# Causal attention and ReLU feed-forward block with conditioned norms and gates

A Trainium2 kernel in raw Bass, and a series of changes to it. Each change is traced through the code, then its result is given.

The kernel runs two batches of 2048 tokens in four chunks of 512. Attention is cut into rounds of one chunk and one head group, and each round into units of four heads. `make_plan` builds one list of steps per section (an intro, a body, and a last body for the last batch), `fit` reorders the middle part with a timing model, and every engine walks that same list and emits its own share of each step. The Tensor engine forms scores in three PSUM banks, the Scalar engine writes `Exp` results into a ring of three slots of `probs`, and Pool masks diagonal units, subtracts weight and projection parts and computes gates. Semaphores whose counts are tallied from the lists order the engines; `probs` and `relu` also hold raw weights or gate scratch during the intro.

## The inputs

The reference program's inputs, by name, type and shape:

~~~text
L0_attn_x: float32 [2, 2048, 256]
L0_attn_wq: float32 [256, 256]
L0_attn_wk: float32 [64, 256]
L0_attn_wv: float32 [64, 256]
L0_attn_wo: float32 [256, 256]
L0_ffn_W1: float32 [256, 1024]
L0_ffn_b1: float32 [1024]
L0_ffn_W2: float32 [1024, 256]
L0_ffn_b2: float32 [256]
L0_c: float32 [2, 256]
L0_wmod: float32 [256, 1536]
~~~

## The kernel

This version passes the check below. Parts that the changes do not touch are left out, as marked.

~~~python
from contextlib import ExitStack
import numpy as np
import concourse.bass as bass
from concourse import mybir
F32 = mybir.dt.float32
F32R = mybir.dt.float32r
BF16 = mybir.dt.bfloat16
ACT = mybir.ActivationFunctionType
ALU = mybir.AluOpType
AX_X = mybir.AxisListType.X
B, S, D = 2, 2048, 256
HEADS, GROUPS, HD = 16, 4, 16
GH = HEADS // GROUPS
INTER = 1024
EPS = 1e-5
SCALE = float(HD) ** -0.5
P = 128
CHUNK = 512
CT = CHUNK // P
CHUNKS = S // CHUNK
TILES = S // P
DH = D // P
MT = INTER // P
HALF_HEADS = HEADS // DH
Q_PARTS = (0, 0, 0, 1, 1, 2)
K_PARTS = (0, 1, 2, 0, 1, 0)
ROWS = len(Q_PARTS) * HD
SHIFT_ROWS = ROWS + 2
VW = 32
RING = 3
BEGUN = 1
DMA = 16
NEG = -3.0e38
BANKS = 8
MISC = 7
SCORE_BANKS = (0, 1, 2)
MAX_BANKS = (3, 4, 5)
OUT_BANK = 6
SPLIT = ("q", "kv", "up")
PIECES = {"q": DH, "kv": DH, "wo": 2, "up": DH, "down": MT}
LEAD = 2.8
AHEAD = CHUNKS - 2
SCALES = 6
LEAD_0 = 3.5
FIRST_PROJECT = 7.5
STACK_DMA = 2500
PROBS = 3
VALUES = 1.9
XN = 1
def columns(c, j):
    return CHUNK - max(0, j - CT * c) * P
def te_time(step):
    if step[0] == "scores":
        return columns(step[1], step[3])
    if step[0] == "values":
        return 4 * columns(step[1], step[3])
    if step[0] == "fill":
        return (3 if step[1] in SPLIT else 4) * CHUNK if step[1] in PIECES else 2 * CHUNK
    return 0
def ve_time(step):
    _, c, _, _, i, k = step
    return CHUNK + 64 if k < c else (i + 1) * P + 64
WINDOW = 16
HOP = 150
ROW_DMA = 2300
class Model:
    def __init__(self):
        self.pe = self.act = self.dve = self.pool = 0.0
        self.done = {("row", 0, 0): ROW_DMA}
        self.exps, self.frees, self.scored = [], [], {}
        self.bank = 0.0
    def get(self, *key):
        return self.done.get(key, float("inf"))
    def ready(self, step):
        kind = step[0]
        if kind == "scores":
            _, c, g, j, h = step
            u = self.number[(c, g, j)]
            when = [self.exps[-RING] + HOP] if len(self.exps) >= RING else [0]
            if u >= PROBS:
                when.append(0 if ("values", self.units[u - PROBS]) in self.done else float("inf"))
            if j == h == 0:
                when.append(self.get("row", c, g))
            return max(when)
        if kind == "values":
            _, c, g, j = step
            when = [self.get("probs", c, g, j)]
            if j == 0 and (c, g) != (0, 0):
                when.append(self.get("o", GROUPS * c + g - 1))
            if j == 0 and c:
                when.append(self.get("v", c))
            if j == CT * (c + 1) - 1 and (c, g) != (0, 0):
                when.append(self.get("oT", GROUPS * c + g - 1))
            return max(when)
        if kind == "max":
            _, c, g, m, i, k = step
            when = [self.frees[-RING] + HOP] if len(self.frees) >= RING else [0]
# ... lines 98 to 131 left out
    def on_act(self, width, ready):
        self.act = max(self.act, ready + HOP) + 52 + 0.83 * width
        return self.act
    def on_dve(self, width, ready):
        self.dve = max(self.dve, ready + HOP) + 65 + 1.04 * width
        return self.dve
    def take(self, step):
# ... lines 139 to 164 left out
            self.pe = max(self.pe, ready) + 60
            self.frees.append(self.on_dve(P, self.pe))
            self.done[("row", *step[1:])] = self.dve + ROW_DMA
        elif kind in ("ln1", "ln2"):
            self.on_dve(D, ready)
            if step[2] == CT - 1:
                self.done[("rstd", kind[2], step[1])] = self.on_dve(400, self.dve) + 1500
        elif kind in ("xn1", "xn2"):
            self.done[("xn", kind[2], step[1])] = self.on_act(D, ready) + HOP
            if step[2] < CT - 1:
                del self.done[("xn", kind[2], step[1])]
        elif kind == "middle":
            _, what, c, n = step
            mid = self.on_act(CHUNK, ready)
            self.pool = max(self.pool, mid + HOP) + 1225
            self.done[("stack", c, n if what == "q" else DH)] = self.pool + STACK_DMA
        elif kind == "fill":
            _, what, c, n, piece = step
            if what in SPLIT:
                cost = 650
            else:
                cost = 860 if what in PIECES else 560
            self.pe = max(self.pe, ready) + cost
            if not ends(step):
                return
            if what in ("xT", "hT"):
                self.bank = self.on_act(CHUNK, self.pe)
                self.done[("h", what, c, n)] = self.on_dve(CHUNK, self.on_act(CHUNK, self.act)) + HOP
            elif what in ("q", "kv"):
                if what == "kv":
                    self.done[("vT", c)] = self.on_act(CHUNK, self.pe) + HOP
# ... lines 196 to 203 left out
            else:
                self.bank = self.done[(what, c, n)] = self.on_dve(CHUNK, self.pe)
def fit(plan):
    model, fitted = Model(), []
    model.units = [s[1:] for s in plan if s[0] == "values"]
    model.number = {u: n for n, u in enumerate(model.units)}
    stream = {"scores": 0, "values": 1, "max": 2, "negmax": 2, "maxrows": 2}
    queues = [[], [], [], []]
    for place, step in enumerate(plan):
        queues[stream.get(step[0], 3)].append((place, step))
    for q in queues:
        q.reverse()
    while any(queues):
        first = min(q[-1][0] for q in queues if q)
        _, _, q = min((max(model.ready(q[-1][1]), model.pe), q[-1][0], n) for n, q in enumerate(queues)
                      if q and q[-1][0] <= first + WINDOW)
        fitted.append(queues[q].pop()[1])
        model.take(fitted[-1])
    return fitted
def make_plan():
    def fill(what, c, count):
        return [("fill", what, c, n, p) for n in range(count) for p in range(PIECES.get(what, 1))]
    def maxima(c, g):
        return [("max", c, g, m, i, k) for m in range(GH) for i in range(CT) for k in range(c + 1)]
    def project(c):
        steps = fill("kv", c, 1) + fill("q", c, 1) + [("middle", "kv", c, 0)]
        return steps + fill("q", c, DH)[DH:] + [("middle", "q", c, 0)] + fill("v", c, 1) + [("middle", "q", c, 1)]
    def stats(kind, c):
        return [(kind, c, i) for i in range(CT)]
    rounds = [(c, g) for c in range(CHUNKS) for g in range(GROUPS)]
# ... lines 234 to 236 left out
    placed = []
    def spread(steps, begin, end):
        for n, step in enumerate(steps):
            placed.append((begin + (n + 0.5) * (end - begin) / len(steps), len(placed), step))
    for u, (c, g, j) in enumerate(units):
        for h in range(GH):
            placed.append((u + h / GH, len(placed), ("scores", c, g, j, h)))
        placed.append((u + VALUES, len(placed), ("values", c, g, j)))
    for n, (c, g) in enumerate(rounds):
        begin, end = start[(c, g)], start[(c, g)] + CT * (c + 1)
        pieces = []
        if n:
            pc, pg = rounds[n - 1]
            pieces += [("fill", "oT", pc, pg, 0)]
        if c + 1 < CHUNKS:
            if g == 0:
                for i in range(CT):
                    placed.append((begin + i / CT, len(placed), ("ln1", c + 1, i)))
                    placed.append((begin + XN + i / CT, len(placed), ("xn1", c + 1, i)))
                pieces += fill("xT", c + 1, DH)
                if c == 0:
                    spread(pieces + project(c + 1), begin + XN + 1, FIRST_PROJECT)
                    pieces = []
            elif g == 1 and c:
                pieces += project(c + 1)
        if c:
            before = c - 1
            if g == 0:
                pieces += fill("ctxT", before, DH) + fill("wo", before, CT // 2)
            elif g == 1:
                for i in range(CT):
                    placed.append((begin + i / CT, len(placed), ("ln2", before, i)))
                    placed.append((begin + XN + i / CT, len(placed), ("xn2", before, i)))
                pieces += fill("hT", before, DH) + fill("up", before, MT)[:MT // 2]
            elif g == 2:
                pieces += fill("up", before, MT)[MT // 2:]
            else:
                pieces += fill("down", before, CT // 2)[:2 * MT if c + 1 < CHUNKS else MT]
        spread(pieces, begin + 1.3, end)
    due = {r: start[r] - (LEAD if r > (1, 0) else LEAD_0) for r in rounds[1:]}
    for r in rounds[1:]:
        placed.append((due[r], len(placed), ("negmax", *r)))
        placed.append((due[r] + 0.9, len(placed), ("maxrows", *r)))
    base = sorted(placed)
    middle, begin = [], 0
    for r in rounds[1:]:
        stop = next(n for n, (_, _, s) in enumerate(base) if s == ("negmax", *r))
        window = [s for _, _, s in base[begin:stop]]
        steps = maxima(*r)
        room = sum(te_time(s) for s in window)
        load = sum(ve_time(s) for s in steps)
        spent = asked = 0.0
        for s in window:
            while steps and (asked + ve_time(steps[0]) / 2) / load <= spent / room:
                asked += ve_time(steps[0])
                middle.append(steps.pop(0))
            middle.append(s)
            spent += te_time(s)
        middle += steps
        begin = stop
    middle += [s for _, _, s in base[begin:]]
    for n in range(SCALES):
        placed_scale = 1 + 2.3 * n
        spot = next(k for k, s in enumerate(middle) if s[0] == "scores" and unit_of[s[1:4]] >= placed_scale)
        middle.insert(spot, ("scale", n))
    middle = [("load", c) for c in range(AHEAD, CHUNKS)] + [("load_back",), ("shifts", 1)] + fit(middle)
    end = CHUNKS - 1
    maxima_0 = maxima(0, 0)
    loads = [("load", c) for c in range(AHEAD)]
    rows = [("negmax", 0, 0), ("maxrows", 0, 0)]
    intro = loads[:1] + stats("ln1", 0) + [("split", "qkv")] + fill("mod", 0, 1) + [("shifts", 0)] + stats("xn1", 0)
    intro += fill("xT", 0, DH) + loads[1:] + project(0) + fill("mod", 0, 2)[1:] + fill("gate", 0, B)
    intro += [("gates",), ("split", "up")] + maxima_0 + rows
    turn = {}
    for ahead_too in (True, False):
        def ahead(steps):
            return steps if ahead_too else []
        up, down = fill("up", end, MT), fill("down", end, CT // 2)
        kept = fill("down", end - 1, CT // 2)[MT:]
        steps = ahead(loads + stats("ln1", 0) + [("shifts", 0)]) + [("fill", "oT", *rounds[-1], 0)]
        steps += ahead(stats("xn1", 0) + kept) + fill("ctxT", end, DH) + ahead(fill("xT", 0, DH))
        steps += fill("wo", end, CT // 2) + stats("ln2", end) + (project(0) if ahead_too else kept)
        steps += stats("xn2", end) + fill("hT", end, DH)
        maxes = ahead(maxima_0)
        for n, piece in enumerate(up):
            steps.append(piece)
            steps += maxes[n:n + 1]
        steps += ahead(rows) + down
        turn[ahead_too] = steps
    return intro, middle + turn[True], middle + turn[False]
def ends(step):
    return step[0] == "fill" and step[4] == PIECES.get(step[1], 1) - 1
class Tally:
    def __init__(self, sections, count, base=0, chosen=None):
        self.base, self.upto, total = base, [], []
        for sec, steps in enumerate(sections):
            upto, sum_ = {}, 0
            for step in steps:
                sum_ += count(step) if count else step in chosen[sec]
                upto[step] = sum_
            self.upto.append(upto)
            total.append(sum_)
        self.intro, self.body = total[0], total[1]
    def value(self, sec, b, k):
        if sec == INTRO:
            return self.base + k
        return b * self.body + (self.intro + self.base + k)
    def before(self, sec, b):
        return self.value(sec, b, 0)
    def at(self, sec, b, step, plus=0):
        return self.value(sec, b, self.upto[sec][step] + plus)
INTRO, BODY, LAST = range(3)
GATE_STEPS = 5
def banks(sections):
    found, ring = [], (MISC,) + SCORE_BANKS
    for steps in sections:
        units = [n for n, s in enumerate(steps) if s[0] == "values"]
        here, turn = {}, 0
        for n, step in enumerate(steps):
            if step[0] == "fill" and step[:4] not in here:
                beside = units and n < units[-1]
                here[step[:4]] = MISC if beside else ring[turn % len(ring)]
                turn += not beside
        found.append(here)
    return found
def adaln_block(nc, x, w_q, w_kv, w_o, w_up, b_up, w_down, b_down, cond, w_mod, out):
# ... lines 363 to 367 left out
    def steps(kind, *rest):
        return lambda s: s[:1 + len(rest)] == (kind, *rest)
    def tally(select, by=1, base=0):
        return Tally(sections, lambda s: by if select(s) else 0, base)
    def last_tile(s, *kinds):
        return s[0] in kinds and s[2] == CT - 1
    def splits(s):
        return ends(s) and s[1] in ("q", "kv")
    def column(s):
        return s[3] if s[1] == "q" else DH
# ... lines 378 to 403 left out
    with ExitStack() as ctx:
        def sb(name, shape, dt=F32):
            return ctx.enter_context(nc.sbuf_tensor(name, shape, dt))
        def sem(name):
            return ctx.enter_context(nc.semaphore(name))
        psum = ctx.enter_context(nc.psum_tensor("psum", [P, BANKS, CHUNK], F32))
# ... lines 410 to 443 left out
        k_stack = sb("k_stack", [P, GROUPS, S], BF16)
        values = sb("values", [P, TILES, GROUPS, VW])
        scratch = sb("scratch", [P, RING, CHUNK], BF16)
        row_max = sb("row_max", [P, GH, CT, CHUNKS])
        neg_max = sb("neg_max", [P, GH, CT])
        neg_parts = sb("neg_parts", [P, 2, GH, CT], BF16)
        neg_rows = sb("neg_rows", [2 * GH * CT, P], BF16)
        probs = sb("probs", [P, PROBS, GH, CHUNK])
        o_sb = sb("o_sb", [P, CHUNK])
        inv_sum = sb("inv_sum", [P, CT, GH])
        ctx_tok = sb("ctx_tok", [P, CT, GROUPS, GH * HD])
        ctxT = sb("ctxT", [P, DH, CHUNK])
        relu = sb("relu", [P, MT, CHUNK])
        wmod = relu[:, 0:6, :].rearrange("p m n -> p (m n)").rearrange("p (k n) -> p k n", k=DH)
        gate_sign, gate_abs = relu[:, 0:B, :], relu[:, B:2 * B, :]
        wup_raw = probs[:, PROBS - 1].rearrange("p h n -> p (h n)").rearrange("p (k n) -> p k n", k=DH)
        wq_raw = probs[:, 0, 0].rearrange("p (k n) -> p k n", k=DH)
        wkv_raw = probs[:, 0, 1, 0:DH * P].rearrange("p (k n) -> p k n", k=DH)
        s_cond = sem("cond_loaded")
        s_wmod = [sem(f"wmod_loaded{n}") for n in range(2)]
        s_raw = {which: sem(f"w_{which}_loaded") for which in ("qkv", "up")}
        s_wback = sem("w_back_loaded")
        s_x = [sem(f"x_loaded{c}") for c in range(CHUNKS)]
        s_stack = [sem(f"stack_loaded{n}") for n in range(DH + 1)]
        s_negrow = sem("neg_rows_in_stack")
        s_out = [sem(f"out_stored{c}") for c in range(CHUNKS)]
        s_fill = sem("fill_ready")
        s_drained = [sem(f"bank_drained{n}") for n in range(BANKS)]
        s_max_ready = sem("max_scores_ready")
        s_max_free = sem("max_scores_free")
        s_neg = sem("neg_max_steps")
        s_scores = sem("scores_ready")
        s_exp = sem("exp_done")
# ... lines 477 to 499 left out
        s_mid = sem("mid_part_ready")
        s_lo = sem("low_part_ready")
        s_vT = sem("vT_ready")
        s_apart = sem("waits_standing_alone")
        s_inv = sem("inv_sum_ready")
        def unit_columns(c, j):
            return max(0, j - CT * c) * P
        def slices(m, n=P):
            return slice(m * n, (m + 1) * n)
        def fill_end(what, c, n):
            return ("fill", what, c, n, PIECES.get(what, 1) - 1)
        def shape_oT(bank):
            return psum[:, bank, :].rearrange("p (i m v) -> p i m v", i=CT, m=GH)
        def batch_of(sec, b, step):
            ahead = step[0] == "shifts" and step[1] == 0 or step[0] == "ln1" and step[1] == 0 \
                or step[0] == "load" and step[1] < AHEAD
            return b + 1 if sec == BODY and ahead else b
        def ring_wait(eng, semaphore, tally, sec, b, n):
            eng.wait_ge(semaphore, tally.value(sec, b, max(n + 1, RING)))
        def wait_drained(eng, sec, b, what, c, n):
            bank = bank_in[sec][("fill", what, c, n)]
            eng.wait_ge(s_drained[bank], drains[bank].at(sec, b, fill_end(what, c, n)))
        def wait_filled(eng, sec, b, step):
            eng.wait_ge(s_fill, fills.at(sec, b, step))
        def wait_apart(eng, semaphore, value):
            eng.wait_ge(semaphore, value)
            eng.sem_inc(s_apart, 1)
        def split_weights(which):
            return [(wkv, wkv_raw, w_kv), (wq, wq_raw, w_q)] if which == "qkv" else [(wup, wup_raw, w_up)]
        block = ctx.enter_context(nc.Block())
        @block.sync
        def _(sp):
# ... lines 532 to 535 left out
            def emit(sec, b):
                for step in sections[sec]:
                    kind = step[0]
                    if kind == "load_back":
                        sp.wait_ge(s_fill, fills.before(sec, b))
                        sp.dma_start(wo_g[:], w_o.rearrange("(k p) n -> p k n", p=P)).then_inc(s_wback, DMA)
                        sp.dma_start(bdown_g[:], b_down.partition_broadcast(P)).then_inc(s_wback, DMA)
# ... lines 543 to 572 left out
                    elif ends(step) and step[1] == "down":
                        _, _, c, n, _ = step
                        wait_drained(sp, sec, b, "down", c, n)
                        sp.dma_start(out[bass.ds(b, 1), slices(2 * c + n, CHUNK // 2), :]
                                     .rearrange("a (t p) d -> p (a t) d", p=P),
# ... lines 578 to 584 left out
        @block.gpsimd
        def _(pool):
            nc.gpsimd.memset(ident[:], 0.0).then_inc(s_cleared, 1)
            nc.gpsimd.memset(ident_b[:], 0.0).then_inc(s_cleared, 1)
            nc.gpsimd.memset(causal[:], 0.0).then_inc(s_cleared, 1)
            nc.gpsimd.memset(mhalf[:], -0.5).then_inc(s_const, 1)
            nc.gpsimd.memset(mone[:], -1.0).then_inc(s_const, 1)
            pool.wait_ge(s_cleared, 3)
            for m in (ident, ident_b):
                nc.gpsimd.affine_select(out=m[:], in_=m[:], compare_op=ALU.not_equal, fill=1.0, base=0,
# ... lines 595 to 598 left out
            nc.gpsimd.memset(values[:], 1.0).then_inc(s_const, 1)
            pool.wait_ge(s_const, 7)
            pool.wait_ge(s_cexp, 1)
            nc.gpsimd.tensor_scalar(cnd_r[:], cnd_e[:], 1.0, None, ALU.add).then_inc(s_csteps, 1)
            pool.wait_ge(s_csteps, 1)
            nc.gpsimd.tensor_tensor(cnd_e[:], cnd_r[:], mone[:], ALU.pow).then_inc(s_csteps, 1)
            pool.wait_ge(s_csteps, 2)
            nc.gpsimd.tensor_tensor(silu[:], cnd[:], cnd_e[:], ALU.mult).then_inc(s_silu, 1)
            pool.wait_ge(s_silu, 1)
            nc.gpsimd.tensor_copy(silu_rep[:], silu[:].unsqueeze(3).to_broadcast([P, DH, B, P])).then_inc(s_rep, 1)
            def emit(sec, b):
                for step in sections[sec]:
                    kind = step[0]
                    if last_tile(step, "ln1", "ln2"):
                        pool.wait_ge(s_var, norms.at(sec, b, step))
                        nc.gpsimd.tensor_tensor(rstd[:], var_eps[:], mhalf[:], ALU.pow).then_inc(s_rstd, 1)
                        pool.wait_ge(s_rstd, rstds.at(sec, b, step, -1))
                        nc.gpsimd.tensor_tensor(shift[:], neg_mean[:], rstd[:], ALU.mult).then_inc(s_rstd, 1)
                    elif last_tile(step, "xn2"):
                        c = step[1]
                        pool.wait_ge(s_xn, xns.at(sec, b, step))
                        if c == 0:
                            pool.wait_ge(s_scaled, scaled.at(sec, b, ("scale", 1)))
                        nc.gpsimd.tensor_tensor(xs[:, c], xs[:, c],
                                                bdown_g[:].unsqueeze(1).to_broadcast([P, CT, D]),
                                                ALU.add).then_inc(s_bias, 1)
                    elif kind == "scale":
                        n = step[1]
                        if n == 0:
                            pool.wait_ge(s_gate, GATE_STEPS)
                            wait_apart(pool, s_wback, 3 * DMA * b + 3 * DMA)
                        ga, gb = (gate[:, bass.ds(b, 1), slices(k, D)] for k in range(2))
                        if n == 0:
# ... lines 632 to 641 left out
                    elif kind == "gates":
                        for n in range(B):
                            wait_drained(pool, sec, b, "gate", 0, n)
                        nc.gpsimd.tensor_scalar(gate_sign, gate[:], 0.0, 2.0, ALU.is_ge, ALU.mult).then_inc(s_gate, 1)
                        pool.wait_ge(s_gate, 1)
                        nc.gpsimd.tensor_scalar(gate_sign, gate_sign, -1.0, None, ALU.add).then_inc(s_gate, 1)
                        pool.wait_ge(s_gate, 2)
                        nc.gpsimd.tensor_tensor(gate_abs, gate_sign, gate[:], ALU.mult).then_inc(s_gate, 1)
                        pool.wait_ge(s_gate, 3)
                        nc.gpsimd.tensor_scalar(gate_abs, gate_abs, 0.25, None, ALU.max).then_inc(s_gate, 1)
                        pool.wait_ge(s_gate, 4)
                        nc.gpsimd.tensor_tensor(gate[:], gate_sign, gate_abs, ALU.mult).then_inc(s_gate, 1)
                    elif step == ("split", "up"):
                        pool.wait_ge(s_w_hi, 3)
                        nc.gpsimd.tensor_tensor(wup[1][:], wup_raw, wup[0][:].bitcast(F32), ALU.subtract).then_inc(s_w, 1)
                    elif kind == "middle":
                        n = column(step)
                        pool.wait_ge(s_mid, projections.at(sec, b, fill_end(*step[1:])))
                        nc.gpsimd.tensor_tensor(part[2][:, n, :], rest[:, n, :], part[1][:, n, :],
                                                ALU.subtract).then_inc(s_lo, 1)
                    elif kind == "scores" and step[1:4] in diagonal and step[4] % 2:
                        _, c, g, j, h = step
                        u, first = unit_no[(c, g, j)], unit_columns(c, j)
                        wait_apart(pool, s_exp, exps.at(sec, b, step))
                        p = probs[:, u % PROBS, h - 1:h + 1, first:first + P]
                        nc.gpsimd.affine_select(out=p, in_=p, compare_op=ALU.is_ge, fill=0.0, base=0,
# ... lines 668 to 674 left out
        def _(act):
            act.dma_start(cnd[:], cond.rearrange("(k p) b -> p k b", p=P)).then_inc(s_cond, DMA)
            for n, columns_ in enumerate((slice(0, 2 * D), slice(2 * D, 6 * D))):
                act.dma_start(wmod[:, :, columns_], w_mod.rearrange("(k p) n -> p k n", p=P)[:, :, columns_])\
                    .then_inc(s_wmod[n], DMA)
            act.sem_inc(s_exp, RING)
            act.wait_ge(s_cond, DMA)
            nc.scalar.activation(cnd_e[:], cnd[:], ACT.Exp, scale=-1.0).then_inc(s_cexp, 1)
            def split_high(sec, b, step, n):
                act.wait_ge(s_stack[n], stacks[n].at(sec, b, step, -DMA * len(Q_PARTS)))
                wait_filled(act, sec, b, step)
                bank = bank_in[sec][step[:4]]
                nc.scalar.activation(part[0][:, n, :], psum[:, bank, :], ACT.Copy).then_inc(s_hi, 1)
            def emit(sec, b):
                for step in sections[sec]:
                    kind = step[0]
                    if kind == "scores":
                        _, c, g, j, h = step
                        u, first = unit_no[(c, g, j)], unit_columns(c, j)
                        n = u * GH + h
                        if u == PROBS - 1 and h == 0:
                            act.wait_ge(s_w, 3)
                        act.wait_ge(s_scores, scores.at(sec, b, step))
                        nc.scalar.activation(probs[:, u % PROBS, h, first:], psum[:, SCORE_BANKS[n % RING], first:],
                                             ACT.Exp, scale=SCALE).then_inc(s_exp, 1)
                    elif kind in ("xn1", "xn2"):
                        _, c, i = step
                        if i == 0:
                            act.wait_ge(s_rstd, rstds.at(sec, b, ("ln" + kind[2], c, CT - 1)))
                            act.wait_ge(s_fill, fills.at(sec, b, step))
                        last = nc.scalar.activation(xn[:, i, :], xs[:, c, i, :], ACT.Identity,
                                                    scale=rstd[:, i:i + 1], bias=shift[:, i:i + 1])
                        if i == CT - 1:
                            last.then_inc(s_xn, 1)
                    elif kind == "values" and step[3] == CT * (step[1] + 1) - 1:
                        act.wait_ge(s_pv, rounds.at(sec, b, step))
                        nc.scalar.activation(o_sb[:], psum[:, OUT_BANK, :], ACT.Copy).then_inc(s_o, 1)
                    elif kind == "split":
                        act.wait_ge(s_raw[step[1]], 2 * DMA)
                        for parts, raw, _ in split_weights(step[1]):
                            nc.scalar.activation(parts[0][:], raw, ACT.Copy).then_inc(s_w_hi, 1)
                    elif kind == "middle":
                        wait_drained(act, sec, b, *step[1:])
                        n = column(step)
                        nc.scalar.activation(part[1][:, n, :], rest[:, n, :], ACT.Copy).then_inc(s_mid, 1)
# ... lines 720 to 724 left out
                    if what in ("xT", "hT"):
                        norm = ("xT", "hT").index(what)
                        if c == 0:
                            act.wait_ge(s_shifts[norm], shifted[norm].at(sec, b, ("shifts", norm)))
                        wait_filled(act, sec, b, step)
                        nc.scalar.activation(hT[:, n, :], src, ACT.Identity, scale=shifts[:, norm, DH + n:DH + n + 1],
                                             bias=shifts[:, norm, n:n + 1]).then_inc(done, 1)
                        wait_drained(act, sec, b, what, c, n)
                        nc.scalar.activation(h_parts[0][:, n, :], hT[:, n, :], ACT.Copy).then_inc(s_h_hi, 1)
                    elif what == "q":
                        split_high(sec, b, step, n)
                    elif what == "kv":
                        wait_filled(act, sec, b, step)
                        nc.scalar.activation(vT[:], psum[0:P // 2, bank, :], ACT.Copy).then_inc(s_vT, 1)
                        split_high(sec, b, step, DH)
                    elif what == "ctxT":
                        wait_filled(act, sec, b, step)
                        nc.scalar.activation(ctxT[:, n, :], src, ACT.Copy).then_inc(done, 1)
                    elif what == "gate":
                        wait_filled(act, sec, b, step)
                        nc.scalar.activation(gate[:, n], src, ACT.Copy).then_inc(done, 1)
                    elif what == "up":
                        wait_filled(act, sec, b, step)
                        nc.scalar.activation(relu[:, n, :], src, ACT.Relu, bias=bup[:, n:n + 1]).then_inc(done, 1)
            emit(INTRO, 0)
# ... lines 750 to 753 left out
        def _(dve):
# ... lines 755 to 757 left out
            def emit(sec, b):
                for step in sections[sec]:
# ... lines 760 to 791 left out
                    elif kind in ("ln1", "ln2"):
# ... lines 793 to 795 left out
                        else:
                            wait_drained(dve, sec, b, "wo", c, i // 2)
                        last = nc.vector.bn_stats(stats[:, i, :], xs[:, c, i, :])
                        if i == CT - 1:
# ... lines 800 to 807 left out
                    elif step == ("split", "qkv"):
                        for n, (parts, raw, _) in enumerate(split_weights("qkv")):
                            dve.wait_ge(s_w_hi, n + 1)
                            nc.vector.tensor_tensor(parts[1][:], raw, parts[0][:].bitcast(F32),
                                                    ALU.subtract).then_inc(s_w, 1)
                    elif kind == "shifts":
                        norm = step[1]
                        if sec == INTRO:
                            dve.wait_ge(s_mod, 2)
                        elif norm == 0:
                            wait_drained(dve, sec, b, "xT", CHUNKS - 1, DH - 1)
                        else:
                            bank = bank_in[BODY][("fill", "hT", CHUNKS - 1, DH - 1)]
                            dve.wait_ge(s_drained[bank], drains[bank].before(sec, b))
                        dve.sem_inc(s_apart, 1)
                        nc.vector.tensor_copy(shifts[:, norm, :].unsqueeze(2),
# ... lines 824 to 860 left out
                    elif what in ("wo", "down"):
                        if what == "down":
                            dve.wait_ge(s_bias, biases.at(sec, b, ("xn2", c, CT - 1)))
                        wait_filled(dve, sec, b, step)
                        to = xs[:, c, slices(n, 2), :]
# ... lines 866 to 872 left out
        def _(pe):
            pe.wait_ge(s_const, 7)
            def split_product(to, w, h, start, stop):
                nc.tensor.matmul(to, w[0], h[0], start=start, stop=False)
                nc.tensor.matmul(to, w[1], h[0], start=False, stop=False)
                return nc.tensor.matmul(to, w[0], h[1], start=False, stop=stop)
            def emit(sec, b):
                for step in sections[sec]:
                    kind = step[0]
                    if kind == "scores":
# ... lines 883 to 885 left out
                        if n == 0:
                            for bank in SCORE_BANKS:
                                pe.wait_ge(s_drained[bank], drains[bank].before(sec, b))
                        if j == 0 and h == 0:
                            pe.wait_ge(s_negrow, negrows.before(sec, b) if c == g == 0
                                       else negrows.at(sec, b, ("maxrows", c, g)))
                        ring_wait(pe, s_exp, scores, sec, b, n)
# ... lines 893 to 895 left out
                    elif kind == "values":
# ... lines 897 to 902 left out
                        elif u == 0:
                            pe.wait_ge(s_drained[MISC], drains[MISC].before(sec, b))
                        pe.wait_ge(s_exp, exps.at(sec, b, ("scores", c, g, j, GH - 1)))
                        if (c, g, j) in diagonal:
# ... lines 907 to 914 left out
                    elif kind == "max":
# ... lines 916 to 918 left out
                        if (m, i, k) == (0, 0, 0) and g in (0, GROUPS // DH):
                            half = g // (GROUPS // DH)
                            for what, n_, col in (("q", half, half), ("kv", 0, DH)):
                                pe.wait_ge(s_stack[col], stacks[col].before(sec, b) if c == 0 and g
                                           else stacks[col].at(sec, b, fill_end(what, c, n_)))
                        ring_wait(pe, s_max_free, maxes, sec, b, n)
# ... lines 925 to 957 left out
                    elif what in ("xT", "hT"):
                        pe.wait_ge(s_xn, xns.at(sec, b, ("xn1" if what == "xT" else "xn2", c, CT - 1)))
                        for i in range(CT):
                            last = nc.tensor.transpose(to[:, slices(i)], xn[:, i, slices(n)], ident[:])
# ... lines 962 to 1012 left out
def kernel(L0_attn_x, L0_attn_wq, L0_attn_wk, L0_attn_wv, L0_attn_wo, L0_ffn_W1, L0_ffn_b1, L0_ffn_W2, L0_ffn_b2,
# ... lines 1014 to 1016 left out
    def by_channel(w, heads):
        return w.reshape(heads, HD, D).transpose(1, 0, 2).reshape(heads * HD, D)
# ... lines 1019 to 1029 left out
    args = [nc.dram_tensor(name, a.shape, mybir.dt.from_np(a.dtype), kind="ExternalInput").ap()
            for name, a in arrays.items()]
    out = nc.dram_tensor("out", (B, S, D), F32, kind="ExternalOutput").ap()
# ... lines 1033 to 1036 left out
~~~

## The check

Each version is built for the chip and then run in the instruction-level simulator with its race detector on. The run must end, and the outputs must be finite and agree with the reference within bounds. A version can fail by a data race (a PSUM bank conflict among them), a semaphore race, a deadlock, NaN or inf, wrong values, a read of memory that it has not written, or a refusal by the build. The simulator fills memory that was never written with NaN and refuses most reads of bytes that still belong to an earlier tile.

## Change 1, to the kernel above

This one passes the check and is taken as given; some later changes start from it.

~~~diff
--- before.py
+++ after.py
@@ -39,11 +39,7 @@
 SPLIT = ("q", "kv", "up")
 PIECES = {"q": DH, "kv": DH, "wo": 2, "up": DH, "down": MT}
 LEAD = 2.8
-AHEAD = CHUNKS - 2
 SCALES = 6
-LEAD_0 = 3.5
-FIRST_PROJECT = 7.5
-STACK_DMA = 2500
 PROBS = 3
 VALUES = 1.9
 XN = 1
@@ -66,7 +62,7 @@
 class Model:
     def __init__(self):
         self.pe = self.act = self.dve = self.pool = 0.0
-        self.done = {("row", 0, 0): ROW_DMA}
+        self.done = {}
         self.exps, self.frees, self.scored = [], [], {}
         self.bank = 0.0
     def get(self, *key):
@@ -79,7 +75,7 @@
             when = [self.exps[-RING] + HOP] if len(self.exps) >= RING else [0]
             if u >= PROBS:
                 when.append(0 if ("values", self.units[u - PROBS]) in self.done else float("inf"))
-            if j == h == 0:
+            if j == h == 0 and (c, g) != (0, 0):
                 when.append(self.get("row", c, g))
             return max(when)
         if kind == "values":
@@ -177,7 +173,7 @@
             _, what, c, n = step
             mid = self.on_act(CHUNK, ready)
             self.pool = max(self.pool, mid + HOP) + 1225
-            self.done[("stack", c, n if what == "q" else DH)] = self.pool + STACK_DMA
+            self.done[("stack", c, n if what == "q" else DH)] = self.pool + ROW_DMA
         elif kind == "fill":
             _, what, c, n, piece = step
             if what in SPLIT:
@@ -254,10 +250,7 @@
                     placed.append((begin + i / CT, len(placed), ("ln1", c + 1, i)))
                     placed.append((begin + XN + i / CT, len(placed), ("xn1", c + 1, i)))
                 pieces += fill("xT", c + 1, DH)
-                if c == 0:
-                    spread(pieces + project(c + 1), begin + XN + 1, FIRST_PROJECT)
-                    pieces = []
-            elif g == 1 and c:
+            elif g == 1:
                 pieces += project(c + 1)
         if c:
             before = c - 1
@@ -271,9 +264,9 @@
             elif g == 2:
                 pieces += fill("up", before, MT)[MT // 2:]
             else:
-                pieces += fill("down", before, CT // 2)[:2 * MT if c + 1 < CHUNKS else MT]
+                pieces += fill("down", before, CT // 2)
         spread(pieces, begin + 1.3, end)
-    due = {r: start[r] - (LEAD if r > (1, 0) else LEAD_0) for r in rounds[1:]}
+    due = {r: start[r] - LEAD for r in rounds[1:]}
     for r in rounds[1:]:
         placed.append((due[r], len(placed), ("negmax", *r)))
         placed.append((due[r] + 0.9, len(placed), ("maxrows", *r)))
@@ -299,10 +292,10 @@
         placed_scale = 1 + 2.3 * n
         spot = next(k for k, s in enumerate(middle) if s[0] == "scores" and unit_of[s[1:4]] >= placed_scale)
         middle.insert(spot, ("scale", n))
-    middle = [("load", c) for c in range(AHEAD, CHUNKS)] + [("load_back",), ("shifts", 1)] + fit(middle)
+    middle = [("load", CHUNKS - 1), ("load_back",), ("shifts", 1)] + fit(middle)
     end = CHUNKS - 1
     maxima_0 = maxima(0, 0)
-    loads = [("load", c) for c in range(AHEAD)]
+    loads = [("load", c) for c in range(CHUNKS - 1)]
     rows = [("negmax", 0, 0), ("maxrows", 0, 0)]
     intro = loads[:1] + stats("ln1", 0) + [("split", "qkv")] + fill("mod", 0, 1) + [("shifts", 0)] + stats("xn1", 0)
     intro += fill("xT", 0, DH) + loads[1:] + project(0) + fill("mod", 0, 2)[1:] + fill("gate", 0, B)
@@ -312,11 +305,9 @@
         def ahead(steps):
             return steps if ahead_too else []
         up, down = fill("up", end, MT), fill("down", end, CT // 2)
-        kept = fill("down", end - 1, CT // 2)[MT:]
         steps = ahead(loads + stats("ln1", 0) + [("shifts", 0)]) + [("fill", "oT", *rounds[-1], 0)]
-        steps += ahead(stats("xn1", 0) + kept) + fill("ctxT", end, DH) + ahead(fill("xT", 0, DH))
-        steps += fill("wo", end, CT // 2) + stats("ln2", end) + (project(0) if ahead_too else kept)
-        steps += stats("xn2", end) + fill("hT", end, DH)
+        steps += ahead(stats("xn1", 0)) + fill("ctxT", end, DH) + ahead(fill("xT", 0, DH)) + fill("wo", end, CT // 2)
+        steps += stats("ln2", end) + ahead(project(0)) + stats("xn2", end) + fill("hT", end, DH)
         maxes = ahead(maxima_0)
         for n, piece in enumerate(up):
             steps.append(piece)
@@ -512,7 +503,7 @@
             return psum[:, bank, :].rearrange("p (i m v) -> p i m v", i=CT, m=GH)
         def batch_of(sec, b, step):
             ahead = step[0] == "shifts" and step[1] == 0 or step[0] == "ln1" and step[1] == 0 \
-                or step[0] == "load" and step[1] < AHEAD
+                or step[0] == "load" and step[1] < CHUNKS - 1
             return b + 1 if sec == BODY and ahead else b
         def ring_wait(eng, semaphore, tally, sec, b, n):
             eng.wait_ge(semaphore, tally.value(sec, b, max(n + 1, RING)))
@@ -692,8 +683,6 @@
                         _, c, g, j, h = step
                         u, first = unit_no[(c, g, j)], unit_columns(c, j)
                         n = u * GH + h
-                        if u == PROBS - 1 and h == 0:
-                            act.wait_ge(s_w, 3)
                         act.wait_ge(s_scores, scores.at(sec, b, step))
                         nc.scalar.activation(probs[:, u % PROBS, h, first:], psum[:, SCORE_BANKS[n % RING], first:],
                                              ACT.Exp, scale=SCALE).then_inc(s_exp, 1)
~~~

## Change 2, on top of change 1

~~~diff
--- before.py
+++ after.py
@@ -447,9 +447,9 @@
         relu = sb("relu", [P, MT, CHUNK])
         wmod = relu[:, 0:6, :].rearrange("p m n -> p (m n)").rearrange("p (k n) -> p k n", k=DH)
         gate_sign, gate_abs = relu[:, 0:B, :], relu[:, B:2 * B, :]
-        wup_raw = probs[:, PROBS - 1].rearrange("p h n -> p (h n)").rearrange("p (k n) -> p k n", k=DH)
-        wq_raw = probs[:, 0, 0].rearrange("p (k n) -> p k n", k=DH)
-        wkv_raw = probs[:, 0, 1, 0:DH * P].rearrange("p (k n) -> p k n", k=DH)
+        wup_raw = probs[:, 0].rearrange("p h n -> p (h n)").rearrange("p (k n) -> p k n", k=DH)
+        wq_raw = probs[:, 1, 0].rearrange("p (k n) -> p k n", k=DH)
+        wkv_raw = probs[:, 1, 1, 0:DH * P].rearrange("p (k n) -> p k n", k=DH)
         s_cond = sem("cond_loaded")
         s_wmod = [sem(f"wmod_loaded{n}") for n in range(2)]
         s_raw = {which: sem(f"w_{which}_loaded") for which in ("qkv", "up")}
~~~

The change moves the staging view `wup_raw` from `probs[:, PROBS - 1]` to `probs[:, 0]`, and `wq_raw` and `wkv_raw` from `probs[:, 0]` to `probs[:, 1]`. Two things are to be checked: whether the first `Exp` into `probs[:, 0]` is ordered after Pool's subtraction that reads `wup_raw`, and whether the first `Exp` into `probs[:, 1]` is ordered after the Vector engine's reads of `wq_raw` and `wkv_raw`.

`wup_raw` now fills all of `probs[:, 0]`: 2 × 1024 values per partition, the same as 4 × 512. Pool reads it at `("split", "up")`, behind the five gate instructions, and reports only through `.then_inc(s_w, 1)`, the third count of `s_w`. Unit 0 writes this slot, because `u % PROBS` is 0, and its first `scores` step is placed at 0, the head of the planned middle part.

The Scalar engine's `scores` branch waits for `s_scores` and nothing else. The Tensor engine's printed waits there are `s_drained`, `s_negrow` and the `s_exp` ring. Behind them stand the `max` steps and `s_stack`, whose Pool work is the `middle` steps of `project(0)`, listed before `("gates",)`. None of these leads to the third `s_w`, so `Exp` may overwrite weights that Pool is still subtracting.

For `probs[:, 1]`, the Scalar engine runs `wait_drained` at `("middle", "kv", 0, 0)`. Its own `kv` lines raise only `s_vT` and `s_hi`, and Pool cannot access PSUM, so that drain is the Vector engine's, queued after its `("split", "qkv")` reads. Slot 1 is ordered; slot 0 is a race.

Verdict: it fails with a data race.

Result: the version failed with a data race.

~~~text
RaceCondition: Single-core race (core 0)
WRITE(probs) without proper synchronization with prior op READ(probs) which is Pool instruction #29, but this WRITE is only synchronized with Pool instructions through #23.
Prior Instruction I-470 :  PL TensorTensor wait:S[weight_high_part_ready]>=3 out=[dt.float32r@wup1_set:[[2048, 128], [1, 2048]]] in=[dt.float32@probs_set:[[6144, 128], [1, 2048]], dt.float32@wup0_set:[[2048, 128], [1, 2048]]] op=AluOpType.subtract  update:S[weight_parts_ready]++1
Current Instruction I-1440 : ACT Activation wait:S[scores_ready]>=1 out=[dt.float32@probs_set:[[6144, 128], [1, 512]]] in=[dt.float32@psum_set:[[4096, 128], [1, 512]], 0, 0.25, 0] func=ActivationFunctionType.Exp  update:S[exp_done]++1
~~~

## Change 3, to the kernel above

This one passes the check and is taken as given; a later change starts from it.

~~~diff
--- before.py
+++ after.py
@@ -79,7 +79,7 @@
             when = [self.exps[-RING] + HOP] if len(self.exps) >= RING else [0]
             if u >= PROBS:
                 when.append(0 if ("values", self.units[u - PROBS]) in self.done else float("inf"))
-            if j == h == 0:
+            if j == h == 0 and (c, g) != (0, 0):
                 when.append(self.get("row", c, g))
             return max(when)
         if kind == "values":
@@ -177,7 +177,7 @@
             _, what, c, n = step
             mid = self.on_act(CHUNK, ready)
             self.pool = max(self.pool, mid + HOP) + 1225
-            self.done[("stack", c, n if what == "q" else DH)] = self.pool + STACK_DMA
+            self.done[("stack", c, n if what == "q" else DH)] = self.pool + ROW_DMA
         elif kind == "fill":
             _, what, c, n, piece = step
             if what in SPLIT:
@@ -254,10 +254,7 @@
                     placed.append((begin + i / CT, len(placed), ("ln1", c + 1, i)))
                     placed.append((begin + XN + i / CT, len(placed), ("xn1", c + 1, i)))
                 pieces += fill("xT", c + 1, DH)
-                if c == 0:
-                    spread(pieces + project(c + 1), begin + XN + 1, FIRST_PROJECT)
-                    pieces = []
-            elif g == 1 and c:
+            elif g == 1:
                 pieces += project(c + 1)
         if c:
             before = c - 1
~~~

## Change 4, on top of change 3

~~~diff
--- before.py
+++ after.py
@@ -41,9 +41,6 @@
 LEAD = 2.8
 AHEAD = CHUNKS - 2
 SCALES = 6
-LEAD_0 = 3.5
-FIRST_PROJECT = 7.5
-STACK_DMA = 2500
 PROBS = 3
 VALUES = 1.9
 XN = 1
@@ -66,7 +63,7 @@
 class Model:
     def __init__(self):
         self.pe = self.act = self.dve = self.pool = 0.0
-        self.done = {("row", 0, 0): ROW_DMA}
+        self.done = {}
         self.exps, self.frees, self.scored = [], [], {}
         self.bank = 0.0
     def get(self, *key):
@@ -270,7 +267,7 @@
             else:
                 pieces += fill("down", before, CT // 2)[:2 * MT if c + 1 < CHUNKS else MT]
         spread(pieces, begin + 1.3, end)
-    due = {r: start[r] - (LEAD if r > (1, 0) else LEAD_0) for r in rounds[1:]}
+    due = {r: start[r] - LEAD for r in rounds[1:]}
     for r in rounds[1:]:
         placed.append((due[r], len(placed), ("negmax", *r)))
         placed.append((due[r] + 0.9, len(placed), ("maxrows", *r)))
~~~

The change removes `LEAD_0`, `FIRST_PROJECT` and `STACK_DMA`, starts `Model.done` empty, and makes the `negmax` of every round after the first due `LEAD` before its start. Two things are to be checked: whether `fit` needs no `("row", 0, 0)` entry to order the first `scores` step, and whether `maxrows` of each early round still precedes on the Tensor engine the `scores` steps that wait for it on `s_negrow`.

The printed reader of a `"row"` key is the `scores` case of `Model.ready`. In the version it starts from, its test is `if j == h == 0 and (c, g) != (0, 0):`, so round (0, 0) is never looked up. The engine's own wait for that round is `negrows.before(sec, b)`, the count of rows issued in earlier sections: `rows` ends `intro`, and `ahead(rows)` stands in the body before. The entry orders nothing.

`maxrows` is placed at `due[r] + 0.9`, now start − 1.9, and the round's first `scores` at its start, so `maxrows` has the lower place. `max`, `negmax` and `maxrows` share stream 2 and pop in order. Until the row is recorded, `get` returns `inf` for that `scores` step. The head of stream 2 then has a lower place, passes `first + WINDOW` whenever `scores` does, and wins a tie of two infinite times by place.

So `maxrows` comes first in the one list that all engines walk. The `max` steps of round (1, 0) start behind a `negmax` due at 9.2 instead of 8.5, farther from `project(1)`, which is spread to end by 8.

Verdict: it passes the check.

Result: the version passed the check.

## Change 5, on top of change 1

~~~diff
--- before.py
+++ after.py
@@ -683,6 +683,8 @@
                         _, c, g, j, h = step
                         u, first = unit_no[(c, g, j)], unit_columns(c, j)
                         n = u * GH + h
+                        if u == PROBS - 1 and h == 0:
+                            act.wait_ge(s_w, 3)
                         act.wait_ge(s_scores, scores.at(sec, b, step))
                         nc.scalar.activation(probs[:, u % PROBS, h, first:], psum[:, SCORE_BANKS[n % RING], first:],
                                              ACT.Exp, scale=SCALE).then_inc(s_exp, 1)
~~~

The change makes the Scalar engine wait for `s_w` to reach 3 before the first `Exp` of unit `PROBS - 1`. Two things are to be checked: whether all three `s_w` increments can arrive without any Scalar engine step that comes after this wait, and whether no `Exp` writes `probs[:, PROBS - 1]`, where `wup_raw` lies, before this wait in the engine's order.

`s_w` is raised three times. The Vector engine adds one for each of the two matrices in `("split", "qkv")`, and Pool adds one in `("split", "up")` after `pool.wait_ge(s_w_hi, 3)`. Those three counts are the Scalar engine's own weight copies, two for `"qkv"` and one for `"up"`. Pool's preceding `("gates",)` waits for the drained `gate` fills and its own `s_gate`. All of these steps are in `intro`, while the new wait sits at a `scores` step of the body, emitted after `emit(INTRO, 0)`. The count reaches 3 with the Scalar engine parked there. The splits never recur and the 3 has no batch term, so the second batch passes at once.

`Exp` writes `probs[:, u % PROBS, h, first:]`, so slot 2 belongs to units 2, 5, 8 and so on. `scores` steps are placed at `u + h / GH`, and `fit` keeps them in one stream popped in order. The first writer is therefore `u == 2`, `h == 0`, and the wait stands directly before it. The Trainium skill's PSUM page calls the Scalar queue strict FIFO, so every later write to the slot follows Pool's completed read.

Verdict: it passes the check.

Result: the version passed the check.
